# A change to a kernel

A Trainium2 kernel in raw Bass. Each change is traced through the code before it is run; then its result is given, and at the end why.

## The inputs

From the reference program:

~~~python
kernel_name = 'mk_adj_resnorm_d4_adj_r2_64a9f6'
~~~

The reference program's inputs, by name, type and shape:

~~~text
x: float32 [64, 128, 128]
adj: int32 [64, 128, 128]
nodemask: float32 [64, 128]
L0_gnn_W_fwd: float32 [128, 128]
L0_gnn_W_bwd: float32 [128, 128]
L0_gnn_W_loop: float32 [128, 128]
L0_gnn_Wg_fwd: float32 [128, 128]
L0_gnn_Wg_bwd: float32 [128, 128]
L0_gnn_Wg_loop: float32 [128, 128]
L0_gnn_b_fwd: float32 [39, 128]
L0_gnn_b_bwd: float32 [39, 128]
L0_gnn_b_loop: float32 [1, 128]
L0_gnn_bg_fwd: float32 [39, 128]
L0_gnn_bg_bwd: float32 [39, 128]
L0_gnn_bg_loop: float32 [1, 128]
L1_gnn_W: float32 [128, 128]
L1_gnn_a_1: float32 [128, 1]
L1_gnn_a_2: float32 [128, 1]
L1_gnn_a_12: float32 [128, 128]
L1_gnn_W_1: float32 [128, 128]
L1_gnn_W_2: float32 [128, 128]
L2_gnn_Wq: float32 [128, 128]
L2_gnn_bq: float32 [128]
L2_gnn_Wk: float32 [128, 128]
L2_gnn_bk: float32 [128]
L2_gnn_Wv: float32 [128, 128]
L2_gnn_bv: float32 [128]
L2_gnn_Wo: float32 [128, 128]
L2_gnn_bo: float32 [128]
L3_gnn_W: float32 [128, 128]
L3_gnn_a: float32 [32]
~~~

## The kernel

This version passes the check below. Parts that the changes do not touch are left out, as marked.

~~~python
from contextlib import ExitStack
import concourse.bass as bass
from concourse import mybir
F32 = mybir.dt.float32
BF16 = mybir.dt.bfloat16
I32 = mybir.dt.int32
ALU = mybir.AluOpType
ACT = mybir.ActivationFunctionType
AX = mybir.AxisListType
GRAPHS, N, D = 64, 128, 128
LAYERS = 4
G = 4
BATCHES = GRAPHS // G
W = G * D
HEADS = 8
HD = D // HEADS
HP = 32
HQ = 4
ALPHA = 0.2
EPS = 1e-5
MASKED = -1e30
REL_LAST = 40
RELS = REL_LAST - 1
def need(eng, sem, value):
    if not isinstance(value, int) or value > 0:
        eng.wait_ge(sem, value)
def need_or(eng, sem, value, before, count):
    if isinstance(value, int) and value <= 0:
        eng.wait_ge(before, count)
    else:
        eng.wait_ge(sem, value)
AHEAD, BEHIND = 5, 13
def graph(t):
    return 0 <= t < GRAPHS
def real(b):
    return not isinstance(b, int) or 0 <= b < BATCHES
def every_batch(eng, body, before=False, after=0):
    for b in range(-1 if before else 0, BATCHES + after):
        body(b, b % 2, b // 2)
def later_layers(layer1, layer2, layer3):
    for t in range(BATCHES + 1):
        layer1(t)
    for t in range(-4, 0):
        layer2(t)
    for t in range(3):
        layer1(BATCHES + 1 + t)
        layer2(t)
    two_layers(layer2, layer3)
def two_layers(layer2, layer3):
    for t in range(3, GRAPHS):
        layer2(t)
    for t in range(-AHEAD, GRAPHS + BEHIND):
        layer2(GRAPHS + AHEAD + t)
        layer3(t)
def build(nc, t, out):
    ctx = ExitStack()
    with ctx:
        def sb(name, shape, dt=F32):
            return ctx.enter_context(nc.sbuf_tensor(name, shape, dt))
        sems = {}
        def sem(name):
            if name not in sems:
                sems[name] = ctx.enter_context(nc.semaphore(name))
            return sems[name]
        quad = ctx.enter_context(nc.psum_tensor("quad", [128, 2048], F32))
        pair = [quad[:, i * 1024:i * 1024 + 1024] for i in range(2)]
        pair += [ctx.enter_context(nc.psum_tensor(f"pair{i}", [128, 1024], F32))[:] for i in range(2, 4)]
        bank = [pair[i // 2][:, i % 2 * 512:i % 2 * 512 + 512] for i in range(8)]
        def cols(i, n=D):
            return slice(i * n, i * n + n)
# ... lines 71 to 77 left out
        NAT = ["L0_gnn_W_loop", "L0_gnn_Wg_loop", "L1_gnn_W", "L1_gnn_a_12", "L2_gnn_Wq", "L2_gnn_Wk",
# ... lines 79 to 88 left out
        minus_one = sb("minus_one", [128, 1])
        a_cols = sb("a_cols", [128, 2])
        qk_bias = sb("qk_bias", [128, 4])
        evenodd = sb("evenodd", [128, 2])
        bk2 = sb("bk2", [128, 2])
# ... lines 94 to 100 left out
        w12c = sb("w12c", [128, 2 * D])
# ... lines 102 to 107 left out
        qT_w = sb("qT_w", [128, 128])
        kT_w = sb("kT_w", [128, 128])
# ... lines 110 to 114 left out
        X = sb("X", [128, GRAPHS * D])
# ... lines 116 to 123 left out
        xT = [sb(f"xT{s}", [128, W]) for s in range(2)]
        yb = [sb(f"yb{s}", [128, W]) for s in range(4)]
# ... lines 126 to 133 left out
        y2 = [hg[s][:, W:2 * W] for s in range(2)]
        small_t = vals
        lk = [work[s][:, 0:W] for s in range(2)]
        e1 = loopm
        pT1 = [work[s][:, W:2 * W] for s in range(2)]
        elu = [sb(f"elu{s}", [128, W]) for s in range(2)]
        xw1 = [sb(f"xw1{s}", [128, W]) for s in range(2)]
        z1 = [sb(f"z1{s}", [128, W]) for s in range(2)]
        nm1 = [sb(f"nm1{s}", [128, G]) for s in range(2)]
        den1 = [sb(f"den1{s}", [128, G]) for s in range(2)]
        rd1 = [sb(f"rd1{s}", [128, G]) for s in range(2)]
        qT = [uT[s] for s in range(2)]
        arena = sb("arena", [128, 16 * W])
        adj = arena[:].bitcast(I32)
        P2 = [arena[:, cols(i, 2 * W)] for i in range(3)]
        pT2 = [arena[:, cols(3 + i, 2 * W)] for i in range(2)]
        kk = [arena[:, cols(5 + i, 2 * W)] for i in range(2)]
        on = [arena[:, cols(14 + i, W)] for i in range(2)]
        onT = y2[0]
        t3 = kk
        vx = [sb(f"vx{s}", [128, G * HEADS * HP]) for s in range(2)]
# ... lines 155 to 159 left out
        block = ctx.enter_context(nc.Block())
        def v3(ap, a):
            return ap.rearrange("p (a c) -> p a c", a=a)
        def x_of(b):
            return X[:, bass.ts(b, W)]
        def adj_of(b):
            return adj[:, bass.ts(b, W)]
        def heads_of(mask, b, g):
            return mask[:, bass.ts(G * b + g, N)].unsqueeze(1).broadcast_to([128, HQ, N])
        def y_of(L, b):
            return yb[b % 4 if L == 3 else b % 2]
        def early(t):
            return bank[3] if t < 0 else bank[6]
        def proj(t):
            return bank[0] if t < 0 else bank[6]
        def out_bank(b):
            return bank[6] if b < BATCHES - 2 else bank[4]
        prep = []
        def add(dst, lhsT, rhs=None, after=-1):
            prep.append((dst, lhsT, rhs, after))
            return len(prep) - 1
# ... lines 181 to 185 left out
        for half in range(2):
# ... lines 187 to 200 left out
        for k in ("fwd", "bwd"):
            add(hg_w[k][:, D:2 * D], nat[f"L0_gnn_W_{k}"], gT[k][:], gT_at[k])
        def prep_copies(eng, copy, steps):
            for i in steps:
                dst = prep[i][0]
                eng.wait_ge(sem("prep_mm"), i + 1)
                copy(dst, bank[4 + i % 4][:, 0:dst.shape[-1]]).then_inc(sem("prep"), 1)
        def prep_pe(pe, steps):
            for i in steps:
                dst, lhsT, rhs, after = prep[i]
                need(pe, sem("prep"), max(after + 1, i - 3))
                o = bank[4 + i % 4][:, 0:dst.shape[-1]]
                if rhs is None:
                    last = nc.tensor.transpose(o, lhsT, identf[:])
                else:
                    last = nc.tensor.matmul(o, lhsT, rhs, start=True, stop=True)
                last.then_inc(sem("prep_mm"), 1)
            pe.wait_ge(sem("prep"), steps[-1] + 1)
# ... lines 219 to 226 left out
        STEPS = GRAPHS * (RELS + 1)
        def if_general(eng, body):
            eng.wait_ge(sem("flag_set"), 1)
            value = eng.value_load(flag[0:1, 0:1], min_val=0, max_val=1)
            with eng.If(value > 0):
                eng.wait_ge(sem("L0_norm_done"), BATCHES)
                body(eng)
                eng.wait_ge(sem("G_again"), 16 * BATCHES)
        def general_steps(eng, step, bias=None):
            step(0, 0, True, 0)
            with eng.Fori(1, GRAPHS) as g:
                step(g, g, True, 0)
            with eng.Fori(0, RELS) as r:
                if bias:
                    bias(r)
                with eng.Fori(0, GRAPHS) as g:
                    step(GRAPHS * (r + 1) + g, g, False, r)
        def general_sync(sp):
            def body(sp):
                def bias(r):
                    sp.wait_ge(sem("G_hg"), GRAPHS * (r + 1))
                    for i, n in enumerate(("b_fwd", "bg_fwd", "b_bwd", "bg_bwd")):
                        src = t[f"L0_gnn_{n}"][bass.ds(r, 1), :].rearrange("a d -> (a d)").partition_broadcast(128)
                        sp.dma_start(gbias[:, cols(i)], src).then_inc(sem("G_bias"), 16)
                def load(i, g, loop, r):
                    need(sp, sem("G_sum"), i)
                    sp.dma_start(gx, t["x"][bass.ds(g, 1)].rearrange("g n d -> (g n) d")).then_inc(sem("G_x"), 16)
                    sp.dma_start(ga, t["adj"][bass.ds(g, 1)].rearrange("g n d -> (g n) d")).then_inc(sem("G_adj"), 16)
                general_steps(sp, load, bias)
                def again(g):
                    sp.wait_ge(sem("G_sum"), STEPS)
                    need(sp, sem("G_y"), g)
                    sp.dma_start(gx, t["x"][bass.ds(g, 1)].rearrange("g n d -> (g n) d")).then_inc(sem("G_x"), 16)
                    sp.wait_ge(sem("G_norm"), g + 1)
                    sp.dma_start(X[:, bass.ts(g, D)], xg[:]).then_inc(sem("G_kept"), 16)
# ... lines 262 to 265 left out
                for b in range(BATCHES):
                    sp.dma_start(v3(adj_of(b), G), t["adj"][bass.ts(b, G)].rearrange("g n m -> n g m")).then_inc(sem("G_again"), 16)
            if_general(sp, body)
        def find_flag(dve):
            dve.wait_ge(sem("top_mm"), 1)
            nc.vector.tensor_reduce(toprow[:], bank[7][0:1, 0:128], AX.X, ALU.max).then_inc(sem("top_set"), 1)
            dve.wait_ge(sem("top_set"), 2)
            nc.vector.tensor_scalar(flag[:], toprow[:], 1.0, None, ALU.is_ge).then_inc(sem("flag_set"), 1)
        def general_dve(dve):
            def body(dve):
                nc.vector.memset(rel[:], 1.0).then_inc(sem("G_rel"), 1)
                nc.vector.memset(gvals, 0.0).then_inc(sem("G_rel"), 1)
                dve.wait_ge(sem("G_rel"), 2)
                def bias(r):
                    dve.wait_ge(sem("G_onehot"), GRAPHS * (r + 1))
                    dve.wait_ge(sem("G_bias"), 64 * (r + 1))
                    nc.vector.tensor_scalar(rel[:], rel[:], 1.0, None, ALU.add).then_inc(sem("G_rel"), 1)
# ... lines 283 to 352 left out
        def general_act(act):
            def body(act):
                def step(i, g, loop, r):
                    act.wait_ge(sem("G_hg"), i + 1)
                    gate = v3(ghg, 4)[:, 1:(2 if loop else 4):2, :]
                    nc.scalar.activation(gate, gate, ACT.Sigmoid).then_inc(sem("G_gate"), 1)
                general_steps(act, step)
            if_general(act, body)
        def general_pe(pe):
            pe.wait_ge(sem("top_set"), 1)
            nc.tensor.transpose(bank[7][0:1, 0:128], topmost[:], identf[:]).then_inc(sem("top_mm"), 1)
            def body(pe):
                def step(i, g, loop, r):
# ... lines 366 to 373 left out
                    else:
                        mm(bank[2][:, 0:2 * D], gxT, hg_w["fwd"][:], start=True, stop=True)
                        mm(bank[2][:, 2 * D:4 * D], gxT, hg_w["bwd"][:], start=True, stop=True).then_inc(sem("G_hg_mm"), 1)
                    pe.wait_ge(sem("G_vals"), i + 1)
                    if loop:
                        mm(bank[3][:, 0:D], onehot[:, N:2 * N], gvals[:, 0:D], start=True, stop=True).then_inc(sem("G_z_mm"), 1)
                    else:
                        mm(bank[3][:, 0:D], onehot[:, 0:N], gvals[:, 0:D], start=True, stop=False)
                        mm(bank[3][:, 0:D], onehot[:, N:2 * N], gvals[:, D:2 * D], start=False, stop=True).then_inc(sem("G_z_mm"), 1)
                general_steps(pe, step)
            if_general(pe, body)
        def general_pool(pool):
            def body(pool):
                def norm(g):
                    need(pool, sem("G_kept"), 16 * g)
                    pool.wait_ge(sem("G_stats"), g + 1)
                    nc.gpsimd.tensor_tensor(gln[:, 2:3], gln[:, 1:2], neghalf[:, 0:1], ALU.pow)
                    pool.drain()
                    nc.gpsimd.tensor_scalar(xg[:], yb[0][:, 0:D], gln[:, 0:1], gln[:, 2:3], ALU.add, ALU.mult)\
                      .then_inc(sem("G_norm"), 1)
                norm(0)
                with pool.Fori(1, GRAPHS) as g:
                    norm(g)
            if_general(pool, body)
        @block.sync
        def _(sp):
            for b in range(BATCHES):
                sp.dma_start(v3(x_of(b), G), t["x"][bass.ts(b, G)].rearrange("g n d -> n g d"))\
                  .then_inc(sem(f"x_loaded{b}"), 16)
                sp.dma_start(v3(adj_of(b), G), t["adj"][bass.ts(b, G)].rearrange("g n m -> n g m"))\
                  .then_inc(sem(f"adj_loaded{b}"), 16)
            general_sync(sp)
            for b in range(BATCHES):
                sp.wait_ge(sem("L3_norm_done"), b + 1)
                sp.dma_start(out[bass.ts(b, G)].rearrange("g n d -> n g d"), v3(x_of(b), G)).then_inc(sem("stored"), 16)
            sp.wait_ge(sem("stored"), 16 * BATCHES)
        def norm_pow(pool, L, b, s, turn):
            pool.wait_ge(sem(f"L{L}_stats_done"), b + 1)
            nc.gpsimd.tensor_tensor(ln[s][:, 2 * G:3 * G], ln[s][:, G:2 * G], neghalf[:], ALU.pow)
            pool.drain()
        def norm_scale(L, b, s, graphs):
            for g in graphs:
                last = nc.gpsimd.tensor_scalar(x_of(b)[:, cols(g)], y_of(L, b)[:, cols(g)], ln[s][:, g:g + 1],
                                               ln[s][:, 2 * G + g:2 * G + g + 1], ALU.add, ALU.mult)
            if g == G - 1:
                last.then_inc(sem(f"L{L}_norm_done"), 1)
        def norm_pool(pool, L, b, s, turn):
            norm_pow(pool, L, b, s, turn)
            norm_scale(L, b, s, range(G))
        def y_slot_free(dve, L, b):
            if L == 3:
                if b < 2:
                    dve.wait_ge(sem("L2_norm_done"), BATCHES - 1 + b)
                need(dve, sem("L3_norm_done"), b - 3)
            elif b < 2:
                if L > 0:
                    dve.wait_ge(sem(f"L{L - 1}_norm_done"), BATCHES - 1 + b)
            else:
                dve.wait_ge(sem(f"L{L}_norm_done"), b - 1)
        def stats_nodes(dve, L, b, s, graphs):
            dve.wait_ge(sem(f"L{L}_y_done"), b + 1)
            for g in graphs:
                nc.vector.bn_stats(bn[s][:, cols(g, 6)], y_of(L, b)[:, cols(g)])
        def stats_done(dve, L, s):
            dve.drain()
            for g in range(G):
                nc.vector.bn_aggr(mv[s][:, cols(g, 2)], bn[s][:, cols(g, 6)])
            dve.drain()
            m = v3(mv[s][:], G)
            nc.vector.tensor_scalar(ln[s][:, 0:G], m[:, :, 0], -1.0, None, ALU.mult)
            nc.vector.tensor_scalar(ln[s][:, G:2 * G], m[:, :, 1], EPS, None, ALU.add)\
              .then_inc(sem(f"L{L}_stats_done"), 1)
        def stats_dve(dve, L, b, s):
            stats_nodes(dve, L, b, s, range(G))
            stats_done(dve, L, s)
        @block.gpsimd
        def _(pool):
# ... lines 451 to 456 left out
            nc.gpsimd.memset(headmask[:], 1.0)
            nc.gpsimd.memset(neghalf[:], -0.5).then_inc(sem("pool_set"), 1)
            steps = 1
            pool.wait_ge(sem("pool_set"), steps)
            def select(out_, pattern, base, op=ALU.not_equal, fill=1.0, step=1):
                nonlocal steps
                nc.gpsimd.affine_select(out=out_, in_=out_, compare_op=op, fill=fill, base=base,
                                        pattern=pattern, channel_multiplier=step).then_inc(sem("pool_set"), 1)
                steps += 1
                pool.wait_ge(sem("pool_set"), steps)
            select(identf[:], [[-1, 128]], 0)
            nc.gpsimd.tensor_copy(identb[:], identf[:]).then_inc(sem("ident"), 1)
            select(headmask[:], [[-HD, HEADS]], 0, ALU.is_ge, 0.0)
            select(headmask[:], [[HD, HEADS]], HD - 1, ALU.is_ge, 0.0, -1)
# ... lines 471 to 473 left out
            select(center[:], [[0, 128]], 1 - D, fill=-1.0)
            select(center[:], [[-1, 128]], 0)
            select(center[:], [[1, 128]], 2 - 2 * D, fill=0.0)
            nc.gpsimd.memset(ep[:], 0.0).then_inc(sem("pool_ready"), 1)
            every_batch(pool, lambda b, s, turn: norm_pool(pool, 0, b, s, turn))
            general_pool(pool)
            def layer1(t):
                b = t - 4
                if real(b):
                    norm_pool(pool, 1, b, b % 2, b // 2)
            def layer2(t):
                if graph(t):
                    pool.wait_ge(sem("L2_max"), t + 1)
                    nc.gpsimd.tensor_tensor(v3(P2[t % 3], HEADS), v3(P2[t % 3], HEADS),
                                            nmx2[t % 2][:].unsqueeze(2).broadcast_to([128, HEADS, N]), ALU.add)\
                      .then_inc(sem("L2_less_max"), 1)
                b, j = t // G - 3, t % G
                if j == 3 and real(b):
                    norm_pow(pool, 2, b, b % 2, b // 2)
                    norm_scale(2, b, b % 2, (0, 1))
                if j == 0 and real(b - 1):
                    norm_scale(2, b - 1, (b - 1) % 2, (2, 3))
            def layer3(t):
                if graph(t - 1):
                    pool.wait_ge(sem("L3_max"), t)
                    p = P2[(t - 1) % 3]
                    nc.gpsimd.tensor_tensor(v3(p, HEADS), v3(p, HEADS),
# ... lines 501 to 503 left out
                if j == 0 and real(b - 2):
                    pool.wait_ge(sem("L3_on"), G * (b - 1))
                    y = y_of(3, b - 2)
                    nc.gpsimd.tensor_tensor(y[:], y[:], x_of(b - 2), ALU.add).then_inc(sem("L3_y_done"), 1)
                if j == 3 and real(b - 2):
                    norm_pow(pool, 3, b - 2, b % 2, b // 2)
# ... lines 510 to 514 left out
        def _(act):
            def row(ap, n):
                return ap.rearrange("a n -> (a n)").partition_broadcast(128) if len(ap.shape) == 2 else ap.partition_broadcast(128)
            def col(ap):
                return ap.rearrange("n a -> n a") if len(ap.shape) == 2 else ap.unsqueeze(1)
            for dst, src in ((nat["L0_gnn_W_loop"], t["L0_gnn_W_loop"][:, :]), (nat["L0_gnn_Wg_loop"], t["L0_gnn_Wg_loop"][:, :]),
                             (hg_bias[:, 0:D], row(t["L0_gnn_b_loop"], D)), (hg_bias[:, D:2 * D], row(t["L0_gnn_bg_loop"], D))):
                act.dma_start(dst, src).then_inc(sem("L0_params"), 16)
            loads = [(nat[n], t[n][:, :]) for n in NAT[2:]]
            loads += [(a_cols[:, 0:1], col(t["L1_gnn_a_1"])), (a_cols[:, 1:2], col(t["L1_gnn_a_2"])),
# ... lines 525 to 530 left out
            def layer0(b, s, turn):
                if real(b + 1):
                    act.wait_ge(sem("L0_xT_mm"), b + 2)
                    need(act, sem("L0_hg_mm"), b)
                    nc.scalar.copy(xT[1 - s][:], bank[0]).then_inc(sem("L0_xT"), 1)
                if real(b):
                    act.wait_ge(sem(f"adj_loaded{b}"), 16)
                    need(act, sem("L0_top"), b - 1)
                    nc.scalar.activation(elu[s][:], adj_of(b), ACT.Relu, bias=minus_one[:],
                                         accum_out=top[:, bass.ds(b, 1)]).then_inc(sem("L0_top"), 1)
                    act.wait_ge(sem("L0_hg_mm"), b + 1)
                    need(act, sem("L0_vals"), b - 1)
# ... lines 543 to 546 left out
                    if isinstance(b, int) and b < 4:
                        share = -(-len(loads) // 4)
                        for dst, src in loads[b * share:(b + 1) * share]:
                            act.dma_start(dst, src).then_inc(sem("params"), 16)
            every_batch(act, layer0, before=True)
            act.wait_ge(sem("params"), 16 * len(loads))
            nc.scalar.mul(qk_bias[:, 2:3], qk_bias[:, 0:1], HD ** -0.5).then_inc(sem("bq_scaled"), 1)
            prep_copies(act, nc.scalar.copy, range(first, len(prep)))
            general_act(act)
            def layer1(t):
                b = t - 1
                if real(b):
                    act.wait_ge(sem("L1_u_mm"), b + 1)
                    need(act, sem("L1_logits_mm"), b - 1)
                    nc.scalar.activation(uT[b % 2], bank[1], ACT.Identity, bias=wa1[:, 0:1]).then_inc(sem("L1_uT"), 1)
                b = t - 2
                if real(b):
                    s = b % 2
                    act.wait_ge(sem("L1_max"), b + 1)
                    need(act, sem("L1_pT_mm"), b - 1)
                    for g in range(G):
                        last = nc.scalar.activation(e1[s][:, cols(g)], lk[s][:, cols(g)], ACT.Exp,
                                                    bias=nm1[s][:, g:g + 1], accum_out=den1[s][:, g:g + 1])
                    last.then_inc(sem("L1_exp"), 1)
                b = t - 3
                if real(b):
                    act.wait_ge(sem("L1_z"), b + 1)
                    need(act, sem("L1_y_done"), b - 1)
                    nc.scalar.activation(elu[b % 2][:], z1[b % 2][:], ACT.Relu, scale=-1.0).then_inc(sem("L1_neg"), 1)
                b = t - 1
                if real(b):
                    act.wait_ge(sem("L1_logits_mm"), b + 1)
                    need(act, sem("L1_leaky"), b - 1)
                    nc.scalar.mul(small_t[b % 2][:], bank[2], ALPHA).then_inc(sem("L1_scaled"), 1)
                b = t - 2
                if real(b):
                    act.wait_ge(sem("L1_pT_mm"), b + 1)
                    need(act, sem("L1_z_mm"), b - 1)
                    nc.scalar.copy(pT1[b % 2], bank[4]).then_inc(sem("L1_pT"), 1)
                if real(t):
                    act.wait_ge(sem("L1_xT_mm"), t + 1)
                    need(act, sem("L1_logits_mm"), t - 1)
                    if t == 0:
                        act.wait_ge(sem("ones_row"), 2)
                    nc.scalar.copy(xT[t % 2][0:D - 1, :], bank[0][0:D - 1, :]).then_inc(sem("L1_xT"), 1)
                b = t - 1
                if real(b):
                    s = b % 2
                    act.wait_ge(sem("L1_xw_mm"), b + 1)
                    need(act, sem("L1_z_mm"), b - 1)
                    need(act, sem("L1_z"), b - 1)
                    for half, dst in ((1, y2), (0, xw1)):
                        for i in range(2):
                            last = nc.scalar.copy(v3(dst[s][:, cols(i, 2 * D)], 2),
                                                  v3(bank[3 + 2 * i], 2)[:, :, cols(half)])
                    last.then_inc(sem("L1_xw"), 1)
                b = t - 3
                if real(b):
                    act.wait_ge(sem("L1_neg"), b + 1)
                    nc.scalar.activation(elu[b % 2][:], elu[b % 2][:], ACT.Exp, scale=-1.0).then_inc(sem("L1_elu_exp"), 1)
            def layer2(t):
                b, j = t // G, t % G
                if j == 1 and real(b + 1):
                    act.wait_ge(sem("L2_xT_mm"), b + 2)
                    need(act, sem("L2_v_mm"), b)
                    nc.scalar.copy(xT[(b + 1) % 2][:], proj(t - 1)).then_inc(sem("L2_xT"), 1)
                if j == 1 and real(b):
                    act.wait_ge(sem("L2_v_mm"), b + 1)
                    need(act, sem("L2_pv_mm"), G * (b - 1))
                    nc.scalar.copy(vx[b % 2][:].rearrange("p (a c) -> p a c", c=HP)[:, :, 0:HD],
                                   v3(bank[7], G * HEADS)).then_inc(sem("L2_v"), 1)
                if j == 2 and real(b + 1):
                    act.wait_ge(sem("L2_k_mm"), b + 2)
                    need(act, sem("L2_s_mm"), G * b)
                    if b == -1:
                        act.wait_ge(sem("kmask_set"), 2)
                        act.wait_ge(sem("mask2_made"), BATCHES)
                    k = kk[(b + 1) % 2].rearrange("p (g e n) -> p e g n", g=G, e=2)
                    for e in range(2):
                        last = nc.scalar.activation(k[:, e], v3(bank[7], G), ACT.Identity, bias=bk2[:, e:e + 1],
                                                    scale=evenodd[:, e:e + 1])
                    last.then_inc(sem("L2_k"), 1)
                if j == 3 and real(b + 1):
                    act.wait_ge(sem("L2_q_mm"), b + 2)
                    need(act, sem("L2_s_mm"), G * b)
                    nc.scalar.activation(qT[(b + 1) % 2], bank[7], ACT.Identity, bias=qk_bias[:, 2:3],
                                         scale=HD ** -0.5).then_inc(sem("L2_q"), 1)
                if graph(t - 3):
                    act.wait_ge(sem("L2_pv_mm"), t - 2)
                    need(act, sem("L2_out_mm"), t - 4)
                    nc.scalar.copy(oT[(t - 3) % 2][:], bank[6][:, 0:2 * N]).then_inc(sem("L2_oT"), 1)
                if graph(t - 1):
                    act.wait_ge(sem("L2_less_max"), t)
                    p = P2[(t - 1) % 3]
                    nc.scalar.activation(p, p, ACT.Exp).then_inc(sem("L2_exp"), 1)
                if graph(t - 2):
                    act.wait_ge(sem("L2_pT_mm"), t - 1)
                    need(act, sem("L2_pv_mm"), t - 3)
                    nc.scalar.copy(pT2[t % 2], pair[2]).then_inc(sem("L2_pT"), 1)
            def layer3(t):
                g = t - 4
                if graph(g):
                    act.wait_ge(sem("L3_pT_mm"), g + 1)
                    need(act, sem("L3_pv_mm"), g - 1)
                    nc.scalar.copy(pT2[g % 2], pair[2]).then_inc(sem("L3_pT"), 1)
                b, k = (t + AHEAD - 1) // G, (t + AHEAD - 1) % G
                if real(b):
                    if k == 0:
                        act.wait_ge(sem("L3_xT_mm"), b + 1)
                        need(act, sem("L3_v_mm"), b - 1)
                        nc.scalar.copy(xT[b % 2][:], early(t - 1)).then_inc(sem("L3_xT"), 1)
                    if k == 2:
                        act.wait_ge(sem("L3_eT_mm"), b + 1)
                        need(act, sem("L3_s_mm"), G * (b - 1))
                        nc.scalar.copy(eT[b % 2][:], early(t - 1).bitcast(BF16)[:, 0:W]).then_inc(sem("L3_eT"), 1)
                if graph(t):
                    act.wait_ge(sem("L3_s_mm"), t + 1)
                    need(act, sem("L3_leaky"), t - 1)
                    nc.scalar.mul(t3[t % 2], pair[t % 2], ALPHA).then_inc(sem("L3_scaled"), 1)
                if graph(g):
                    act.wait_ge(sem("L3_pv_mm"), g + 1)
                    need(act, sem("L3_out_mm"), g - 1)
                    nc.scalar.copy(oT[g % 2][:], bank[7][:, 0:2 * N]).then_inc(sem("L3_oT"), 1)
                if k == 3 and real(b):
                    act.wait_ge(sem("L3_v_mm"), b + 1)
                    need(act, sem("L3_pv_mm"), G * (b - 1))
                    nc.scalar.copy(vx[b % 2][:].rearrange("p (a c) -> p a c", c=HP)[:, :, 0:HD],
                                   v3(early(t - 1), G * HEADS)).then_inc(sem("L3_v"), 1)
                if graph(t - 2):
                    act.wait_ge(sem("L3_less_max"), t - 1)
                    p = P2[(t - 2) % 3]
                    nc.scalar.activation(p, p, ACT.Exp).then_inc(sem("L3_exp"), 1)
            later_layers(layer1, layer2, layer3)
        @block.vector
        def _(dve):
# ... lines 682 to 699 left out
            def layer0(b, s, turn):
# ... lines 701 to 709 left out
                    last.then_inc(sem("L0_vals"), 1)
                if real(b - 1):
                    dve.wait_ge(sem("L0_z_mm"), b)
                    y_slot_free(dve, 0, b - 1)
                    nc.vector.scalar_tensor_tensor(yb[1 - s][:], bank[3], 0.0, x_of(b - 1), ALU.max, ALU.add)\
                      .then_inc(sem("L0_y_done"), 1)
                    stats_dve(dve, 0, b - 1, 1 - s)
            every_batch(dve, layer0, after=1)
            for s in range(2):
                nc.vector.memset(xT[s][96:128, :], 1.0).then_inc(sem("ones_row"), 1)
            dve.wait_ge(sem("L0_top"), BATCHES)
            nc.vector.tensor_reduce(topmost[:], top[:], AX.X, ALU.max).then_inc(sem("top_set"), 1)
            find_flag(dve)
            l3_weights(dve)
            general_dve(dve)
            def layer1(t):
                if real(t):
                    nc.vector.tensor_scalar(mask2[:, bass.ts(t, W)], adj_of(t), 0.0, MASKED, ALU.is_equal, ALU.mult)\
                      .then_inc(sem("mask2_made"), 1)
                b = t - 4
                if real(b):
                    stats_dve(dve, 1, b, b % 2)
                b = t - 1
                if real(b):
                    s = b % 2
                    dve.wait_ge(sem("L1_scaled"), b + 1)
                    need(dve, sem("L1_exp"), b - 1)
                    nc.vector.tensor_tensor(lk[s], bank[2], small_t[s][:], ALU.max).then_inc(sem("L1_leaky"), 1)
                    dve.wait_ge(sem("L1_leaky"), b + 1)
                    nc.vector.tensor_reduce(nm1[s][:], v3(lk[s], G), AX.X, ALU.max, negate=True).then_inc(sem("L1_max"), 1)
                b = t - 2
                if real(b):
                    s = b % 2
                    dve.wait_ge(sem("L1_exp"), b + 1)
                    nc.vector.reciprocal(rd1[s][:], den1[s][:]).then_inc(sem("L1_rden"), 1)
                    dve.wait_ge(sem("L1_rden"), b + 1)
                    dve.wait_ge(sem("L1_z_mm"), b + 1)
                    for g in range(G):
                        last = nc.vector.scalar_tensor_tensor(z1[s][:, cols(g)], bank[6][:, cols(g)], rd1[s][:, g:g + 1],
                                                              xw1[s][:, cols(g)], ALU.mult, ALU.add)
                    last.then_inc(sem("L1_z"), 1)
                b = t - 3
                if real(b):
                    s = b % 2
                    dve.wait_ge(sem("L1_elu_exp"), b + 1)
                    nc.vector.scalar_tensor_tensor(elu[s][:], z1[s][:], 0.0, elu[s][:], ALU.max, ALU.add)\
                      .then_inc(sem("L1_elu"), 1)
                    y_slot_free(dve, 1, b)
                    dve.wait_ge(sem("L1_elu"), b + 1)
                    nc.vector.scalar_tensor_tensor(yb[s][:], elu[s][:], -1.0, x_of(b), ALU.add, ALU.add)\
                      .then_inc(sem("L1_y_done"), 1)
            def layer2(t):
                b, j = t // G, t % G
                if graph(t):
                    p = P2[t % 3].rearrange("p (s e n) -> p s e n", s=4, e=2)
                    s = quad[:].rearrange("p (s e n) -> p s e n", s=4, e=4)[:, :, 0:2]
                    dve.wait_ge(sem("L2_s_mm"), t + 1)
                    need(dve, sem("L2_pT_mm"), t - 2)
                    nc.vector.tensor_tensor(p, s, mask2[:, cols(t)].unsqueeze(1).unsqueeze(1).broadcast_to([128, 4, 2, N]), ALU.add)\
                      .then_inc(sem("L2_masked"), 1)
                if j == 2 and real(b - 3):
                    stats_done(dve, 2, (b - 3) % 2)
                if graph(t):
                    dve.wait_ge(sem("L2_masked"), t + 1)
                    need(dve, sem("L2_less_max"), t - 1)
                    nc.vector.tensor_reduce(nmx2[t % 2][:], v3(P2[t % 3], HEADS), AX.X, ALU.max, negate=True)\
                      .then_inc(sem("L2_max"), 1)
                g = t - 4
                if graph(g):
                    o = bank[7][:, 0:2 * N].rearrange("p (h c) -> p h c", h=HEADS)
                    dve.wait_ge(sem("L2_out_mm"), g + 1)
                    nc.vector.reciprocal(rd3[g % 2][:], o[:, :, HD]).then_inc(sem("L2_rden"), 1)
                    if g % G == 0:
                        need(dve, sem("L2_onT_mm"), g // G - 1)
                    dve.wait_ge(sem("L2_rden"), g + 1)
                    nc.vector.tensor_tensor(v3(on[g // G % 2][:, cols(g % G)], HEADS), o[:, :, 0:HD],
                                            rd3[g % 2][:].unsqueeze(2).broadcast_to([128, HEADS, HD]), ALU.mult)\
                      .then_inc(sem("L2_on"), 1)
                if j < 2 and real(b - 3):
                    stats_nodes(dve, 2, b - 3, (b - 3) % 2, (2 * j, 2 * j + 1))
                last = b - 2 == BATCHES - 1
                if j == (0 if last else 2) and real(b - 2):
                    dve.wait_ge(sem("L2_onT_mm"), b - 1)
                    need(dve, sem("L2_o_mm"), b - 2)
                    nc.vector.tensor_copy(onT, out_bank(b - 2)).then_inc(sem("L2_onT"), 1)
                if j == (1 if last else 3) and real(b - 2):
                    dve.wait_ge(sem("L2_o_mm"), b - 1)
                    y_slot_free(dve, 2, b - 2)
                    nc.vector.tensor_tensor(yb[b % 2][:], out_bank(b - 2), x_of(b - 2), ALU.add).then_inc(sem("L2_y_done"), 1)
            def layer3(t):
                g = t - 5
                o = bank[7][:, 2 * N:4 * N].rearrange("p (h c) -> p h c", h=HEADS)
                if graph(g):
                    if g % G == 0:
                        y_slot_free(dve, 3, g // G)
                    dve.wait_ge(sem("L3_out_mm"), g + 1)
                    nc.vector.reciprocal(rd3[g % 2][:], o[:, :, HD]).then_inc(sem("L3_rden"), 1)
                    dve.wait_ge(sem("L3_rden"), g + 1)
                    nc.vector.tensor_tensor(v3(y_of(3, g // G)[:, cols(g % G)], HEADS), o[:, :, 0:HD],
# ... lines 809 to 823 left out
                if graph(t - 1):
                    p = P2[(t - 1) % 3]
                    dve.wait_ge(sem("L3_scaled"), t)
                    need(dve, sem("L3_pT_mm"), t - 3)
                    nc.vector.tensor_tensor(p, pair[(t - 1) % 2], t3[(t - 1) % 2], ALU.max).then_inc(sem("L3_leaky"), 1)
                if j == 3 and real(b - 2):
                    stats_done(dve, 3, b % 2)
# ... lines 831 to 839 left out
        def _(pe):
# ... lines 841 to 843 left out
            prep_pe(pe, range(first))
            def transposes(dst, src, n):
                for i in range(n):
                    last = nc.tensor.transpose(dst[:, cols(i)], src[:, cols(i)], identf[:])
                return last
            def layer0(b, s, turn):
# ... lines 850 to 860 left out
                if real(b + 1):
                    pe.wait_ge(sem(f"x_loaded{b + 1}"), 16)
                    need(pe, sem("L0_xT"), b + 1)
                    transposes(bank[0], x_of(b + 1), G).then_inc(sem("L0_xT_mm"), 1)
                if real(b - 1):
                    pe.wait_ge(sem("L0_vals"), b)
                    need(pe, sem("L0_y_done"), b - 1)
# ... lines 868 to 875 left out
            def layer1(t):
                b = t - 1
                if real(b):
                    s = b % 2
                    pe.wait_ge(sem("L1_xT"), b + 1)
                    need(pe, sem("L1_uT"), b)
                    mm(bank[1], bil[:], xT[s][:], start=True, stop=True).then_inc(sem("L1_u_mm"), 1)
                    need(pe, sem("L1_leaky"), b)
                    mm(bank[2], identb[:], mask1[:, bass.ts(b, W)], start=True, stop=False)
                    need_or(pe, sem("L1_xw"), b, sem("L0_y_done"), BATCHES)
                    for g in range(G):
                        last = mm(bank[3 + 2 * (g // 2)][:, cols(g % 2, 2 * D)], xT[s][:, cols(g)], w12c[:], start=True, stop=True)
                    last.then_inc(sem("L1_xw_mm"), 1)
                    pe.wait_ge(sem("L1_uT"), b + 1)
                    for g in range(G):
                        last = mm(bank[2][:, cols(g)], uT[s][:, cols(g)], xT[s][:, cols(g)], start=False, stop=g == G - 1)
                    last.then_inc(sem("L1_logits_mm"), 1)
                b = t - 2
                if real(b):
                    pe.wait_ge(sem("L1_exp"), b + 1)
                    need(pe, sem("L1_pT"), b)
                    transposes(bank[4], e1[b % 2], G).then_inc(sem("L1_pT_mm"), 1)
                if real(t):
                    pe.wait_ge(sem("L0_norm_done"), t + 1)
                    need(pe, sem("L1_xT"), t)
                    transposes(bank[0], x_of(t), G).then_inc(sem("L1_xT_mm"), 1)
                b = t - 2
                if real(b):
                    pe.wait_ge(sem("L1_pT"), b + 1)
                    need(pe, sem("L1_z"), b)
                    for g in range(G):
                        last = mm(bank[6][:, cols(g)], pT1[b % 2][:, cols(g)], y2[b % 2][:, cols(g)], start=True, stop=True)
                    last.then_inc(sem("L1_z_mm"), 1)
            def back(b):
                if b < BATCHES - 2:
                    need(pe, sem("L2_oT"), G * (b + 2))
                else:
                    pe.wait_ge(sem("L2_pT"), GRAPHS)
                    need(pe, sem("L2_y_done"), b)
                pe.wait_ge(sem("L2_on"), G * (b + 1))
                transposes(out_bank(b), on[b % 2], G).then_inc(sem("L2_onT_mm"), 1)
            def project_out(b):
                pe.wait_ge(sem("L2_onT"), b + 1)
                if b == 0:
                    pe.wait_ge(sem("bo_set"), 8)
                mm(out_bank(b), ones[:], bo3[:], start=True, stop=False)
                for g in range(G):
                    last = mm(out_bank(b)[:, cols(g)], onT[:, cols(g)], oT_w[:], start=False, stop=g == G - 1)
                last.then_inc(sem("L2_o_mm"), 1)
            def layer2(t):
# ... lines 926 to 936 left out
                if j == 1 and real(b):
                    need(pe, sem("L2_on"), t - 4)
                    for g in range(G):
                        last = mm(bank[7][:, cols(g)], xT[s][:, cols(g)], vT_w[:], start=True, stop=True)
                    last.then_inc(sem("L2_v_mm"), 1)
                if j == 2 and real(b + 1):
                    pe.wait_ge(sem("L2_xT"), b + 2)
                    need(pe, sem("L2_v"), b + 1)
                    need(pe, sem("L2_on"), t - 4)
                    mm(bank[7], kT_w[:], xT[1 - s][:], start=True, stop=True).then_inc(sem("L2_k_mm"), 1)
                if j == 3 and real(b - 2) and b - 2 < BATCHES - 2:
                    back(b - 2)
                if j == 3 and real(b + 1):
                    pe.wait_ge(sem("L2_k"), b + 2)
                    need(pe, sem("L2_on"), t - 4)
                    mm(bank[7], qT_w[:], xT[1 - s][:], start=True, stop=True).then_inc(sem("L2_q_mm"), 1)
                g = t - 3
                if graph(g):
                    pe.wait_ge(sem("L2_pT"), g + 1)
                    need(pe, sem("L2_oT"), g)
                    if j == 0:
                        need(pe, sem("L2_y_done"), b - 2)
                    if j == 1 and real(b + 1):
                        pe.wait_ge(sem("L2_xT"), b + 2)
                    if j == 3:
# ... lines 962 to 986 left out
                if j == 0 and real(b + 1):
                    pe.wait_ge(sem("L1_norm_done"), b + 2)
                    if b == 0:
                        pe.wait_ge(sem("L1_z"), BATCHES)
                    need(pe, sem("L2_oT"), t - 2)
                    need(pe, sem("L2_y_done"), b - 2)
                    transposes(proj(t), x_of(b + 1), G).then_inc(sem("L2_xT_mm"), 1)
                if t == GRAPHS + 2:
                    back(BATCHES - 2)
# ... lines 996 to 1002 left out
            def layer3(t):
# ... lines 1004 to 1036 left out
                if real(b):
                    o = early(t)
                    if k == 0:
                        pe.wait_ge(sem("L2_norm_done"), b + 1)
                        need_or(pe, sem("L3_v"), b, sem("L2_masked"), GRAPHS)
                        transposes(o, x_of(b), G).then_inc(sem("L3_xT_mm"), 1)
                    if k == 1:
                        pe.wait_ge(sem("L3_xT"), b + 1)
                        if t == 0:
                            pe.wait_ge(sem("L2_y_done"), BATCHES - 1)
                        for i in range(G):
                            last = mm(o[:, cols(i, 2 * HEADS)], xT[b % 2][:, cols(i)], wh_w[:, D:], start=True, stop=True)
# ... lines 1049 to 1063 left out
def kernel(**inputs):
# ... lines 1065 to 1069 left out
    for name, value in inputs.items():
        a = np.ascontiguousarray(value)
        arrays[f"in_{name}"] = a
        handles[name] = nc.dram_tensor(f"in_{name}", a.shape, mybir.dt.from_np(a.dtype), kind="ExternalInput").ap()
    out = nc.dram_tensor("out", (GRAPHS, N, D), F32, kind="ExternalOutput").ap()
# ... lines 1075 to 1078 left out
~~~

## The check

Each version is built for the chip and then run in the instruction-level simulator with its race detector on. The run must end, and the outputs must be finite and agree with the reference within bounds. A version can fail by a data race, a semaphore race, a deadlock, NaN or inf, wrong values, a read of memory that it has not written, or a refusal by the build. The simulator fills memory that was never written with NaN and refuses most reads of bytes that still belong to an earlier tile.

## Change 1, to the kernel above

~~~diff
--- before.py
+++ after.py
@@ -142,6 +142,7 @@
         nm1 = [sb(f"nm1{s}", [128, G]) for s in range(2)]
         den1 = [sb(f"den1{s}", [128, G]) for s in range(2)]
         rd1 = [sb(f"rd1{s}", [128, G]) for s in range(2)]
+        y2x = [sb(f"y2x{s}", [128, G * (D + 1)]) for s in range(2)]
         qT = [uT[s] for s in range(2)]
         arena = sb("arena", [128, 16 * W])
         adj = arena[:].bitcast(I32)
@@ -168,6 +169,12 @@
             return mask[:, bass.ts(G * b + g, N)].unsqueeze(1).broadcast_to([128, HQ, N])
         def y_of(L, b):
             return yb[b % 4 if L == 3 else b % 2]
+        def z_of(g, n):
+            return bank[6 + g // 2][:, g % 2 * (D + 1):g % 2 * (D + 1) + n]
+        def first_k(b):
+            return bank[1] if b < 0 else bank[7]
+        def first_q(b):
+            return bank[5] if b < 0 else bank[7]
         def early(t):
             return bank[3] if t < 0 else bank[6]
         def proj(t):
@@ -480,7 +487,21 @@
             def layer1(t):
                 b = t - 4
                 if real(b):
-                    norm_pool(pool, 1, b, b % 2, b // 2)
+                    norm_pow(pool, 1, b, b % 2, b // 2)
+                b = t - 1
+                if real(b):
+                    p = v3(lk[b % 2], G)
+                    pool.wait_ge(sem("L1_max"), b + 1)
+                    nc.gpsimd.tensor_tensor(p, p, nm1[b % 2][:].unsqueeze(2).broadcast_to([128, G, N]), ALU.add)\
+                      .then_inc(sem("L1_less_max"), 1)
+                b = t - 3
+                if real(b):
+                    pool.wait_ge(sem("L1_elu"), b + 1)
+                    nc.gpsimd.tensor_tensor(yb[b % 2][:], elu[b % 2][:], x_of(b), ALU.add)\
+                      .then_inc(sem("L1_y_done"), 1)
+                b = t - 4
+                if real(b):
+                    norm_scale(1, b, b % 2, range(G))
             def layer2(t):
                 if graph(t):
                     pool.wait_ge(sem("L2_max"), t + 1)
@@ -562,48 +583,46 @@
                 b = t - 2
                 if real(b):
                     s = b % 2
-                    act.wait_ge(sem("L1_max"), b + 1)
+                    act.wait_ge(sem("L1_less_max"), b + 1)
                     need(act, sem("L1_pT_mm"), b - 1)
-                    for g in range(G):
-                        last = nc.scalar.activation(e1[s][:, cols(g)], lk[s][:, cols(g)], ACT.Exp,
-                                                    bias=nm1[s][:, g:g + 1], accum_out=den1[s][:, g:g + 1])
-                    last.then_inc(sem("L1_exp"), 1)
+                    nc.scalar.activation(e1[s][:], lk[s], ACT.Exp).then_inc(sem("L1_exp"), 1)
                 b = t - 3
                 if real(b):
                     act.wait_ge(sem("L1_z"), b + 1)
                     need(act, sem("L1_y_done"), b - 1)
-                    nc.scalar.activation(elu[b % 2][:], z1[b % 2][:], ACT.Relu, scale=-1.0).then_inc(sem("L1_neg"), 1)
+                    nc.scalar.activation(elu[b % 2][:], z1[b % 2][:], ACT.Relu, bias=minus_one[:], scale=-1.0).then_inc(sem("L1_neg"), 1)
                 b = t - 1
                 if real(b):
                     act.wait_ge(sem("L1_logits_mm"), b + 1)
                     need(act, sem("L1_leaky"), b - 1)
                     nc.scalar.mul(small_t[b % 2][:], bank[2], ALPHA).then_inc(sem("L1_scaled"), 1)
+                if real(t):
+                    act.wait_ge(sem("L1_xT_mm"), t + 1)
+                    need(act, sem("L1_xw_mm"), t - 1)
+                    if t == 0:
+                        act.wait_ge(sem("ones_row"), 2)
+                    nc.scalar.copy(xT[t % 2][0:D - 1, :], bank[0][0:D - 1, :]).then_inc(sem("L1_xT"), 1)
                 b = t - 2
                 if real(b):
                     act.wait_ge(sem("L1_pT_mm"), b + 1)
                     need(act, sem("L1_z_mm"), b - 1)
                     nc.scalar.copy(pT1[b % 2], bank[4]).then_inc(sem("L1_pT"), 1)
-                if real(t):
-                    act.wait_ge(sem("L1_xT_mm"), t + 1)
-                    need(act, sem("L1_logits_mm"), t - 1)
-                    if t == 0:
-                        act.wait_ge(sem("ones_row"), 2)
-                    nc.scalar.copy(xT[t % 2][0:D - 1, :], bank[0][0:D - 1, :]).then_inc(sem("L1_xT"), 1)
+                b = t - 3
+                if real(b):
+                    act.wait_ge(sem("L1_neg"), b + 1)
+                    nc.scalar.activation(elu[b % 2][:], elu[b % 2][:], ACT.Exp, scale=-1.0).then_inc(sem("L1_elu_exp"), 1)
                 b = t - 1
                 if real(b):
                     s = b % 2
                     act.wait_ge(sem("L1_xw_mm"), b + 1)
                     need(act, sem("L1_z_mm"), b - 1)
                     need(act, sem("L1_z"), b - 1)
-                    for half, dst in ((1, y2), (0, xw1)):
-                        for i in range(2):
-                            last = nc.scalar.copy(v3(dst[s][:, cols(i, 2 * D)], 2),
-                                                  v3(bank[3 + 2 * i], 2)[:, :, cols(half)])
+                    for i in range(2):
+                        nc.scalar.copy(v3(y2x[s][:], G)[:, 2 * i:2 * i + 2, 0:D], v3(bank[3 + 2 * i], 2)[:, :, cols(1)])
+                    for i in range(2):
+                        last = nc.scalar.activation(v3(xw1[s][:, cols(i, 2 * D)], 2), v3(bank[3 + 2 * i], 2)[:, :, cols(0)],
+                                                    ACT.Identity, bias=minus_one[:])
                     last.then_inc(sem("L1_xw"), 1)
-                b = t - 3
-                if real(b):
-                    act.wait_ge(sem("L1_neg"), b + 1)
-                    nc.scalar.activation(elu[b % 2][:], elu[b % 2][:], ACT.Exp, scale=-1.0).then_inc(sem("L1_elu_exp"), 1)
             def layer2(t):
                 b, j = t // G, t % G
                 if j == 1 and real(b + 1):
@@ -623,13 +642,13 @@
                         act.wait_ge(sem("mask2_made"), BATCHES)
                     k = kk[(b + 1) % 2].rearrange("p (g e n) -> p e g n", g=G, e=2)
                     for e in range(2):
-                        last = nc.scalar.activation(k[:, e], v3(bank[7], G), ACT.Identity, bias=bk2[:, e:e + 1],
+                        last = nc.scalar.activation(k[:, e], v3(first_k(b), G), ACT.Identity, bias=bk2[:, e:e + 1],
                                                     scale=evenodd[:, e:e + 1])
                     last.then_inc(sem("L2_k"), 1)
                 if j == 3 and real(b + 1):
                     act.wait_ge(sem("L2_q_mm"), b + 2)
                     need(act, sem("L2_s_mm"), G * b)
-                    nc.scalar.activation(qT[(b + 1) % 2], bank[7], ACT.Identity, bias=qk_bias[:, 2:3],
+                    nc.scalar.activation(qT[(b + 1) % 2], first_q(b), ACT.Identity, bias=qk_bias[:, 2:3],
                                          scale=HD ** -0.5).then_inc(sem("L2_q"), 1)
                 if graph(t - 3):
                     act.wait_ge(sem("L2_pv_mm"), t - 2)
@@ -716,6 +735,7 @@
                     stats_dve(dve, 0, b - 1, 1 - s)
             every_batch(dve, layer0, after=1)
             for s in range(2):
+                nc.vector.memset(v3(y2x[s][:], G)[:, :, D:D + 1], 1.0)
                 nc.vector.memset(xT[s][96:128, :], 1.0).then_inc(sem("ones_row"), 1)
             dve.wait_ge(sem("L0_top"), BATCHES)
             nc.vector.tensor_reduce(topmost[:], top[:], AX.X, ALU.max).then_inc(sem("top_set"), 1)
@@ -737,27 +757,23 @@
                     nc.vector.tensor_tensor(lk[s], bank[2], small_t[s][:], ALU.max).then_inc(sem("L1_leaky"), 1)
                     dve.wait_ge(sem("L1_leaky"), b + 1)
                     nc.vector.tensor_reduce(nm1[s][:], v3(lk[s], G), AX.X, ALU.max, negate=True).then_inc(sem("L1_max"), 1)
+                b = t - 3
+                if real(b):
+                    s = b % 2
+                    dve.wait_ge(sem("L1_elu_exp"), b + 1)
+                    nc.vector.scalar_tensor_tensor(elu[s][:], z1[s][:], -1.0, elu[s][:], ALU.max, ALU.add)\
+                      .then_inc(sem("L1_elu"), 1)
                 b = t - 2
                 if real(b):
                     s = b % 2
-                    dve.wait_ge(sem("L1_exp"), b + 1)
-                    nc.vector.reciprocal(rd1[s][:], den1[s][:]).then_inc(sem("L1_rden"), 1)
+                    dve.wait_ge(sem("L1_z_mm"), b + 1)
+                    nc.vector.reciprocal(rd1[s][:].rearrange("p (i g) -> p i g", i=2), v3(pair[3], 2)[:, :, D:2 * D + 2:D + 1])\
+                      .then_inc(sem("L1_rden"), 1)
                     dve.wait_ge(sem("L1_rden"), b + 1)
-                    dve.wait_ge(sem("L1_z_mm"), b + 1)
                     for g in range(G):
-                        last = nc.vector.scalar_tensor_tensor(z1[s][:, cols(g)], bank[6][:, cols(g)], rd1[s][:, g:g + 1],
+                        last = nc.vector.scalar_tensor_tensor(z1[s][:, cols(g)], z_of(g, D), rd1[s][:, g:g + 1],
                                                               xw1[s][:, cols(g)], ALU.mult, ALU.add)
                     last.then_inc(sem("L1_z"), 1)
-                b = t - 3
-                if real(b):
-                    s = b % 2
-                    dve.wait_ge(sem("L1_elu_exp"), b + 1)
-                    nc.vector.scalar_tensor_tensor(elu[s][:], z1[s][:], 0.0, elu[s][:], ALU.max, ALU.add)\
-                      .then_inc(sem("L1_elu"), 1)
-                    y_slot_free(dve, 1, b)
-                    dve.wait_ge(sem("L1_elu"), b + 1)
-                    nc.vector.scalar_tensor_tensor(yb[s][:], elu[s][:], -1.0, x_of(b), ALU.add, ALU.add)\
-                      .then_inc(sem("L1_y_done"), 1)
             def layer2(t):
                 b, j = t // G, t % G
                 if graph(t):
@@ -882,10 +898,11 @@
                     mm(bank[1], bil[:], xT[s][:], start=True, stop=True).then_inc(sem("L1_u_mm"), 1)
                     need(pe, sem("L1_leaky"), b)
                     mm(bank[2], identb[:], mask1[:, bass.ts(b, W)], start=True, stop=False)
-                    need_or(pe, sem("L1_xw"), b, sem("L0_y_done"), BATCHES)
-                    for g in range(G):
-                        last = mm(bank[3 + 2 * (g // 2)][:, cols(g % 2, 2 * D)], xT[s][:, cols(g)], w12c[:], start=True, stop=True)
-                    last.then_inc(sem("L1_xw_mm"), 1)
+                if real(t):
+                    pe.wait_ge(sem("L0_norm_done"), t + 1)
+                    need(pe, sem("L1_xT"), t)
+                    transposes(bank[0], x_of(t), G).then_inc(sem("L1_xT_mm"), 1)
+                if real(b):
                     pe.wait_ge(sem("L1_uT"), b + 1)
                     for g in range(G):
                         last = mm(bank[2][:, cols(g)], uT[s][:, cols(g)], xT[s][:, cols(g)], start=False, stop=g == G - 1)
@@ -895,16 +912,19 @@
                     pe.wait_ge(sem("L1_exp"), b + 1)
                     need(pe, sem("L1_pT"), b)
                     transposes(bank[4], e1[b % 2], G).then_inc(sem("L1_pT_mm"), 1)
-                if real(t):
-                    pe.wait_ge(sem("L0_norm_done"), t + 1)
-                    need(pe, sem("L1_xT"), t)
-                    transposes(bank[0], x_of(t), G).then_inc(sem("L1_xT_mm"), 1)
+                b = t - 1
+                if real(b):
+                    need_or(pe, sem("L1_xw"), b, sem("L0_y_done"), BATCHES)
+                    for g in range(G):
+                        last = mm(bank[3 + 2 * (g // 2)][:, cols(g % 2, 2 * D)], xT[s][:, cols(g)], w12c[:], start=True, stop=True)
+                    last.then_inc(sem("L1_xw_mm"), 1)
                 b = t - 2
                 if real(b):
                     pe.wait_ge(sem("L1_pT"), b + 1)
+                    pe.wait_ge(sem("L1_xw"), b + 1)
                     need(pe, sem("L1_z"), b)
                     for g in range(G):
-                        last = mm(bank[6][:, cols(g)], pT1[b % 2][:, cols(g)], y2[b % 2][:, cols(g)], start=True, stop=True)
+                        last = mm(z_of(g, D + 1), pT1[b % 2][:, cols(g)], y2x[b % 2][:, cols(g, D + 1)], start=True, stop=True)
                     last.then_inc(sem("L1_z_mm"), 1)
             def back(b):
                 if b < BATCHES - 2:
@@ -943,13 +963,15 @@
                     pe.wait_ge(sem("L2_xT"), b + 2)
                     need(pe, sem("L2_v"), b + 1)
                     need(pe, sem("L2_on"), t - 4)
-                    mm(bank[7], kT_w[:], xT[1 - s][:], start=True, stop=True).then_inc(sem("L2_k_mm"), 1)
+                    mm(first_k(b), kT_w[:], xT[1 - s][:], start=True, stop=True).then_inc(sem("L2_k_mm"), 1)
                 if j == 3 and real(b - 2) and b - 2 < BATCHES - 2:
                     back(b - 2)
                 if j == 3 and real(b + 1):
                     pe.wait_ge(sem("L2_k"), b + 2)
+                    if b < 0:
+                        pe.wait_ge(sem("L1_xw"), BATCHES)
                     need(pe, sem("L2_on"), t - 4)
-                    mm(bank[7], qT_w[:], xT[1 - s][:], start=True, stop=True).then_inc(sem("L2_q_mm"), 1)
+                    mm(first_q(b), qT_w[:], xT[1 - s][:], start=True, stop=True).then_inc(sem("L2_q_mm"), 1)
                 g = t - 3
                 if graph(g):
                     pe.wait_ge(sem("L2_pT"), g + 1)
~~~

### Trace

1. Hunks in order.
 - New SBUF `y2x`: 2 × [128, 516] fp32, 4128 bytes per partition in all.
 - New views `z_of` (banks 6 and 7), `first_k` (bank 1 or 7), `first_q` (bank 5 or 7).
 - Pool `layer1`: `norm_pow` split from `norm_scale`; new `L1_less_max` add on `lk`; new y add on `yb` with `L1_y_done`.
 - ACT `layer1`: one Exp without bias or accumulator, `minus_one` bias on Relu and on the `xw1` copy, xT copy moved and gated by `L1_xw_mm`, `elu_exp` moved up, copies into `y2x`.
 - ACT `layer2`: k and q read `first_k`/`first_q`.
 - DVE: ones into column D of `y2x`; elu moved before z; reciprocal read from `pair[3]`; y add and its `y_slot_free` removed.
 - PE `layer1`: transposes before logits, xw later, z 129 wide with a wait on `L1_xw`. PE `layer2`: k and q retargeted, one wait on `L1_xw`.

2. Shapes. `z_of(g, 129)` covers columns 0:129 or 129:258 of bank 6 (g 0, 1) or 7 (g 2, 3), inside one 512-column bank. The second `start=True` clears the bits of the whole bank, but every group is one matmul, and clearing leaves data alone, as the Trainium skill states on its PSUM page. The reciprocal slice `D:2*D + 2:D + 1` is 128:258:129, columns 128 and 257 of each bank, giving [128,2,2] against `rd1` viewed as [128,2,2]. Order is 2i+g, matching `rd1[s][:, g:g + 1]`. One DVE instruction over two PSUM banks is allowed, and it is the only PSUM input.

3. Arithmetic. DVE makes nm1 = −max, Pool makes lk − max, ACT takes exp. Column D of `y2x` is 1.0, so column 128 of z is the row sum of p; the divisor is right. `xw1` carries −1, so z1 = z − 1. Relu(−z1 − 1) = relu(−z), and exp of its negative is exp(min(z,0)). DVE forms max(z − 1, −1) + exp = max(z,0) − 1 + exp, which is ELU. Pool adds x. The values agree with the old form.

4. Are the ones written before use? The `y2x` memset has no increment, but the following `xT` memset on the same DVE queue has `ones_row`. DVE is strict FIFO, and ACT waits for 2 at t=0, then PE follows through `L1_xT`. The ACT copies write only `0:D`, so the column survives. Closed.

5. `lk` chain at b=0: DVE leaky and max at t=1, Pool waits `L1_max` 1 and writes in place, ACT at t=2 waits `L1_less_max` 1. At b=2 DVE rewrites `lk[0]` and `nm1[0]` under `need(dve, sem("L1_exp"), b - 1)` = 1, and that Exp followed Pool's read of `nm1[0]`. Ordered.

6. Does losing `y_slot_free` expose `yb`? Pool writes `yb[b%2]` at t=b+3. Its previous reader is `norm_scale` for b−2 at t=b+2, also on Pool. Between them, at t=b+3, `norm_pow(b-1)` ends with `pool.drain()`. For b=0 the last reader is L0 batch 14, and L0 batch 15's drain follows it. For b=1, `norm_pow(0)` drains at t=4. DVE's stats read of b−2 finished before `L1_stats_done`, which Pool waited for. The new Pool writer also needs `x_of(b)`: L0's norm wrote it long before `L1_elu`, and the L1 `norm_scale` overwriting it comes at t=b+4, behind another drain wherever one is present; for b=0 `norm_pow(0)` is that drain.

7. `ln[s]`: DVE rewrites it for b+2 only after `L1_y_done` b+3, which Pool issues at t=b+5, after `norm_scale(b)` at t=b+4 and the drain at t=b+5. Closed by `dve.wait_ge(sem(f"L{L}_y_done"), b + 1)`.

8. `elu[s]`: ACT's neg for b waits `L1_y_done` b−1, so Pool has read batch b−2. `z1[s]`: DVE rewrites it at t=b+2, after elu(b−2) at t=b+1, which waited `L1_elu_exp`, hence ACT's neg read. Both hold.

9. xT reuse. ACT writes `xT[t%2]` after `need(act, sem("L1_xw_mm"), t - 1)`, so batch t−2's xw is finished. In PE order u and logits of that batch come before xw, and matmuls complete in program order. At t=2 the value is 1, reached at PE t=1. Bank 0 is rewritten only after `need(pe, sem("L1_xT"), t)`.

10. `xw1` and `y2x`. PE now does `pe.wait_ge(sem("L1_xw"), b + 1)` before z, and DVE waits `L1_z_mm` b+1, so DVE's read of `xw1` follows. Overwrite at b+2 needs `L1_z_mm` and `L1_z` at b+1. Fine.

11. Banks 6 and 7 at the start. Bank 7 last held the `topmost` transpose, read by DVE in `find_flag`. The z of b=0 comes after `L1_pT` 1, `L1_exp`, `L1_less_max`, `L1_max`, and DVE reaches `L1_max` after `find_flag`. Prep banks are released by `pe.wait_ge(sem("prep"), ...)`. Between batches, `need(pe, sem("L1_z"), b)` keeps PE off DVE's reads, reciprocal included.

12. Banks at the seam. Layer 1 runs t=0..16, then layer 2 t=−4..−1, then layer1(17). k goes to bank 1: PE already waited `L1_uT` 16 in layer1(16), so that bank is read out. q goes to bank 5: `pe.wait_ge(sem("L1_xw"), BATCHES)` covers ACT's read of batch 15. z of b=15 is in banks 6 and 7 at layer1(17). The next printed writes are `proj(0)` into bank 6, after `L1_z` 16, and v at t=1 into bank 7, later on PE. With the first k and q out of bank 7, their writes do not meet DVE's read of z of b=14 there. Score writes and pT are in left-out `layer2` lines; pT into bank 5 must consume exp of scores that consume q.

13. Deadlock, middle trip t=8. ACT: uT(7), exp(6) from Pool t=7, neg(5) from DVE t=7, scaled(7), xT(8), pT(6), elu_exp(5), xw(7). PE: u(7), transposes(8) needing `L1_xT` 8 from ACT t=7, logits(7), pT_mm(6), xw(7), z(6) needing `L1_xw` 7 from ACT t=7. DVE: stats(4) from Pool's y(4) at t=7, leaky(7), elu(5), z(6). Pool: norm_pow(4), less_max(7), y(5), norm_scale(4). Each wait goes to an earlier trip or an earlier item.

14. Tail. Pool layer2(0) waits `L2_max` 1 between layer1(17) and (18). DVE layer2(0) comes after DVE layer1(17), which needs only y(13) of Pool t=16 and z(15) of PE layer1(17). ACT layer1(17) supplies exp(15) from Pool t=16. DVE layer1(18) needs y(14), issued at Pool t=17. The last y is at t=18 and the last norm at t=19. `ACT` q at t=−1 waits only PE. No cycle shows.

15. Operands. Pool touches only SBUF (`lk`, `nm1`, `elu`, `X`, `yb`). `minus_one` is already a bias in `layer0`. Growth of SBUF is about 4 KiB and the total cannot be formed from the printed lines. `mm` is defined in left-out lines, so its treatment of a 129-column operand is unseen; the Trainium skill names no rule against an odd fp32 width.

16. Weighing: no fault is found. The riskiest new access is z in bank 7 at layer1(17) next to layer 2's use of that bank; `pe.wait_ge(sem("L1_z"), BATCHES)` at t=0 closes it, with `first_k` and `first_q` keeping earlier writes away. Forecast: the version should pass, with residual doubt over space and the unseen `mm`.

Verdict before the run: it passes the check (chance of passing: 80 in 100).

### Result

The version passed the check. It also gave the right result on a Trainium2 chip.

## Why change 1 passed

A near version was refused by the build:

~~~text
ValueError: I-440: Engine Pool is invalid for TensorScalarPtr instruction. Must be DVE. A scalar_tensor_tensor runs only on the Vector engine (DVE), and the compiler refuses the program. Use nc.vector.scalar_tensor_tensor
  line 456, in build: @block.gpsimd
  line 534, in _: later_layers(layer1, layer2, layer3)
  line 42, in later_layers: layer1(t)
  line 500, in layer1: nc.gpsimd.scalar_tensor_tensor(yb[b % 2][:], elu[b % 2][:], -1.0, x_of(b), ALU.add, ALU.add)\
~~~

From that version to this one:

~~~diff
--- before.py
+++ after.py
@@ -498,5 +498,5 @@
                 if real(b):
                     pool.wait_ge(sem("L1_elu"), b + 1)
-                    nc.gpsimd.scalar_tensor_tensor(yb[b % 2][:], elu[b % 2][:], -1.0, x_of(b), ALU.add, ALU.add)\
+                    nc.gpsimd.tensor_tensor(yb[b % 2][:], elu[b % 2][:], x_of(b), ALU.add)\
                       .then_inc(sem("L1_y_done"), 1)
                 b = t - 4
@@ -591,5 +591,5 @@
                     act.wait_ge(sem("L1_z"), b + 1)
                     need(act, sem("L1_y_done"), b - 1)
-                    nc.scalar.activation(elu[b % 2][:], z1[b % 2][:], ACT.Relu, scale=-1.0).then_inc(sem("L1_neg"), 1)
+                    nc.scalar.activation(elu[b % 2][:], z1[b % 2][:], ACT.Relu, bias=minus_one[:], scale=-1.0).then_inc(sem("L1_neg"), 1)
                 b = t - 1
                 if real(b):
@@ -621,5 +621,6 @@
                         nc.scalar.copy(v3(y2x[s][:], G)[:, 2 * i:2 * i + 2, 0:D], v3(bank[3 + 2 * i], 2)[:, :, cols(1)])
                     for i in range(2):
-                        last = nc.scalar.copy(v3(xw1[s][:, cols(i, 2 * D)], 2), v3(bank[3 + 2 * i], 2)[:, :, cols(0)])
+                        last = nc.scalar.activation(v3(xw1[s][:, cols(i, 2 * D)], 2), v3(bank[3 + 2 * i], 2)[:, :, cols(0)],
+                                                    ACT.Identity, bias=minus_one[:])
                     last.then_inc(sem("L1_xw"), 1)
             def layer2(t):
@@ -761,5 +762,5 @@
                     s = b % 2
                     dve.wait_ge(sem("L1_elu_exp"), b + 1)
-                    nc.vector.scalar_tensor_tensor(elu[s][:], z1[s][:], 0.0, elu[s][:], ALU.max, ALU.add)\
+                    nc.vector.scalar_tensor_tensor(elu[s][:], z1[s][:], -1.0, elu[s][:], ALU.max, ALU.add)\
                       .then_inc(sem("L1_elu"), 1)
                 b = t - 2
~~~

The easiest place to break was the move of the layer-1 residual add from the Vector engine to Pool. Before change 1, `nc.vector.scalar_tensor_tensor(yb[s][:], elu[s][:], -1.0, x_of(b), ALU.add, ALU.add)` did two adds in one instruction.

The near version issued the same form as `nc.gpsimd.scalar_tensor_tensor`. The build refused it: "Engine Pool is invalid for TensorScalarPtr instruction. Must be DVE." That rule comes from the message. The near version gave no program, so nothing of it was run.

This version uses `nc.gpsimd.tensor_tensor(yb[b % 2][:], elu[b % 2][:], x_of(b), ALU.add)`, which has no room for the -1. The constant moves upstream. `ACT.Identity, bias=minus_one[:]` makes `xw1` one lower, so z1 = z - 1. Relu with bias -1 and scale -1 gives relu(-z1 - 1) = relu(-z). The maximum against -1.0 gives max(z, 0) - 1. ELU therefore already carries its -1 when Pool adds x.

The four differing places belong together: the plain add without the three shifts would leave y one too high. The build, the simulator and the chip run all accepted the result.

The trace in hindsight. Steps 3 and 15 decided it: step 3 followed the -1 through `xw1`, Relu and the maximum, and step 15 placed Pool's operands in SBUF. Step 15 did not ask which instruction forms Pool accepts, the point on which the near version failed.

Step 14 is false in "needs only y(13) of Pool t=16 and z(15)": DVE layer1(17) also runs ELU for batch 14 and waits `L1_elu_exp` 15, which ACT layer1(17) supplies. No cycle follows from it.

Steps 12 and 15 lean on left-out lines, for the layer-2 score and pT writes, `mm` and the SBUF total. The pass settles the doubts over space and the 129-column operand.

To carry over. When an elementwise instruction moves from the Vector engine to Pool, check that Pool accepts that form: here `scalar_tensor_tensor` is refused and `tensor_tensor` is accepted. If the replacement drops a constant, follow that constant through every producer and consumer.
